# A change to a kernel

A Trainium2 kernel in raw Bass. Each change is traced through the code before it is run; then its result is given, and at the end why.

## The inputs

The reference program's inputs, by name, type and shape:

~~~text
x: float32 [2, 512, 1024]
ctx_4096: float32 [2, 1024, 1024]
L0_attn_attn_qkvw: float32 [1024, 3072]
L0_attn_attn_qkvb: float32 [3072]
L0_attn_attn_ow: float32 [1024, 1024]
L0_attn_attn_ob: float32 [1024]
L0_xattn_x1_scale: float32 [1]
L0_xattn_x1_zp: float32 [1]
L0_xattn_x2_scale: float32 [1]
L0_xattn_x2_zp: float32 [1]
L0_ffn_W_base: float32 [1024, 1024]
L0_ffn_b_base: float32 [1024]
L0_ffn_W_router: float32 [8, 1024]
L0_ffn_A: float32 [8, 16, 1024]
L0_ffn_B: float32 [8, 1024, 16]
~~~

## The kernel

This version passes the check below. Parts that the changes do not touch are left out, as marked.

~~~python
import concourse.bass as bass
from concourse import mybir
from concourse.alu_op_type import AluOpType as ALU
from contextlib import ExitStack
def decoder_layer(nc, xT, x, wqkv, qkvb, ow, ob, ctx_in, scales, wbT, bb, art, bt, out):
    f32, f32r, bf16, u32 = mybir.dt.float32, mybir.dt.float32r, mybir.dt.bfloat16, mybir.dt.uint32
    ACT = mybir.ActivationFunctionType
    AX = mybir.AxisListType.X
    P = 128
    H = x.shape[1]
    TOK = x.shape[0]
    NB = ctx_in.shape[0]
    S = TOK // NB
    KT = H // P
    HD = 32
    HPG = P // HD
    G = H // P
    QT = S // P
    NS = HPG * QT
    UNITS = G * NB
    SM_SCALE = float(HD) ** -0.5
    NE = 8
    ER = art.shape[2] - NE
    R = ER // NE
    SCALING = 32.0 / R
    EPS = 1e-5
    QMAX = 255.0
    MAGIC = 1.5 * 2.0 ** 23
    PACK_HI2, PACK_LO, SHIFT = HD, 2 * HD, 3 * HD
    NT = TOK // P
    PACK_INC = 6 * 16
    FIRST = KT - 1
    es = ExitStack()
    with es:
        KB = 1024
        base = 16512
        def at(name, off, shape, dt):
            return nc.alloc_sbuf_tensor_at(name, shape, dt, offset=base + int(off * KB))
# ... lines 39 to 41 left out
        w_hi = at("w_hi", 64, [P, 3, KT, P], f32r)
        w_lo = at("w_lo", 76, [P, 3, KT, P], f32r)
        w_raw = at("w_raw", 88, [P, 3, KT, P], f32)
# ... lines 45 to 49 left out
        kp = at("kp", 124, [P, 2, HPG, S], f32r)
# ... lines 51 to 61 left out
        bias = at("bias", 191.875, [P, G, 3], f32)
# ... lines 63 to 100 left out
        banks = [es.enter_context(nc.psum_tensor(f"bank{i}", [P, 512], f32)) for i in range(8)]
        PROJ0, PROJ1, ST0, CTX = 0, 1, 4, 6
        MAX = (2, 3, 7)
        def rows_bank(s):
            return PROJ1 if isinstance(s, int) and s == UNITS else PROJ0
        def recip_bank(s):
            if isinstance(s, int) and s >= UNITS:
                return PROJ1 if s == UNITS else MAX[2]
            return CTX
        def context_bank(u):
            return PROJ0 if isinstance(u, int) and u == UNITS - 2 else CTX
        ctx_d = nc.dram_tensor("ctx_scratch", [H, TOK], f32).ap()
        c2_d = nc.dram_tensor("c2_scratch", [NB * KT, P, H], bf16).ap()
        x2_d = nc.dram_tensor("x2_scratch", [TOK, H], f32).ap()
        r_d = nc.dram_tensor("r_scratch", [NS, P], f32).ap()
# ... lines 116 to 120 left out
        ctx_out const_ok idb_ok ctxq_in ctxq_1 ctxq_2 ctxq_ok c2_out ow_hi ow_lo wb_in const_w
        cs_mm corr_ok sc_ok
        cx_hi_ok cx_lo_ok cx7_in cx7_hi cx7_lo xr_ok a_half a_mm r1_half r1_ok st1 mv1 ve1 rstd1 nm1 x1_ok qp1 qp2 c1_ok tr_mm c1T_ok
        rs_mm b_mm k1 kc_ok x1c_ok t_ok r2_ok st2 mv2 ve2 rstd2 nm2 x2_ok
        bt_in bt_hi_ok bt_ok art_in wb_hi wb_lo_even wb_lo_odd xt_mm xt_ok xthi_ok xtlo_ok h_mm rv1 rv2 rv3 re_ok
        rw1 weights comb_ok hw_ok hwt_mm hwthi_ok hwtlo_ok c_mm c_half xb_ok r3_ok st3 mv3 ve3 rstd3 nm3
        o_ok o_first o_second r3_half passed plus_ok scale_q w_scaled""".split()
        sem = {n: es.enter_context(nc.semaphore(n)) for n in names}
        big_in = [[es.enter_context(nc.semaphore(f"big_in{b}_{k}")) for k in range(KT)] for b in range(NB)]
        c2_in = [es.enter_context(nc.semaphore(f"c2_in{b}")) for b in range(NB)]
        wv_in = es.enter_context(nc.semaphore("wv_in"))
        by_parity = {n: [es.enter_context(nc.semaphore(f"{n}_{q}")) for q in range(2)]
                     for n in ("a_in", "xr_in", "x2_in", "x2_out", "o_out")}
        packed = [es.enter_context(nc.semaphore(f"packed{j}")) for j in range(HPG)]
        block = es.enter_context(nc.Block())
        def steps_of(eng, step):
            step(0, 0, 0)
            step(1, 1, 0)
            step(2, 0, 1)
            step(3, 1, 1)
            with eng.Fori(2, G - 1) as g:
                step(2 * g, 0, g)
                step(2 * g + 1, 1, g)
            for s in range(UNITS - 2, UNITS + 2):
                step(s, s % 2, s // 2)
        def stages(s):
            if not isinstance(s, int):
                return True, True, True
            return s < UNITS, 1 <= s <= UNITS, s >= 2
        def divides(s):
            return not isinstance(s, int) or s >= 3
        def score_slot(n, second):
            return 8 + (32 * n + 14) // 15 if second else 2 + (38 * n + 14) // 15
        def wait_alone(eng, semaphore, value):
            eng.wait_ge(semaphore, value)
            eng.sem_inc(sem["passed"], 1)
        def bank(i, lo=0, hi=512):
            return banks[i][:, lo:hi]
        @block.sync
        def _(sp):
            def load_x(b, k):
                sp.dma_start(big_raw[:, k, b * S:(b + 1) * S], xT[k * P:(k + 1) * P, b * S:(b + 1) * S]).then_inc(big_in[b][k], 16)
            wq_v = wqkv.rearrange("g p a k c -> g p (a k c)")
            for k in range(KT):
                sp.dma_start(w_raw[:, 0:2, k], wqkv[0, :, 0:2, k]).then_inc(big_in[0][k], 16)
                load_x(0, k)
            sp.dma_start(bias[:, :, :], qkvb).then_inc(sem["bias_in"], 16)
            sp.dma_start(w_raw[:, 2], wqkv[0, :, 2]).then_inc(wv_in, 16)
            for k in range(KT):
                load_x(1, k)
            for n in range(4):
                sp.dma_start(sc[:, n:n + 1], scales[n].rearrange("(a n) -> a n", a=1).to_broadcast([P, 1])).then_inc(sem["const_in"], 16)
            def pack(s, par, j, which):
                rows = slice(j * HD, (j + 1) * HD)
                if which == "q":
                    parts = ((qp, 0, q_hi), (qp, PACK_HI2, q_lo), (qp, PACK_LO, q_hi))
                else:
                    parts = ((kp, 0, k_hi), (kp, PACK_HI2, k_hi), (kp, PACK_LO, k_lo))
                if not isinstance(s, int) or s >= 2:
                    sp.wait_ge(sem["st_mm"], NS * (s - 2) + QT * (j + 1))
                for dst, row, src in parts:
                    sp.dma_start(dst[row:row + HD, par, j, :].bitcast(f32), src[rows, :].bitcast(f32)).then_inc(packed[j], 16)
            def load_ow(h, projected):
                sp.wait_ge(sem["proj_done"], projected)
                for k in range(KT):
                    sp.dma_start(big_raw[:, k, h * S:(h + 1) * S], ow[k * P:(k + 1) * P, h * S:(h + 1) * S]).then_inc(big_in[h][k], 16)
            def load_c2(b):
                sp.wait_ge(sem["c2_out"], 16 * KT * (b + 1))
                sp.dma_start(c2[:, b], c2_d[b * KT:(b + 1) * KT].rearrange("k p n -> p k n")).then_inc(c2_in[b], 16)
            def store_context(u, q, gu):
                wait_alone(sp, sem["ctx_ok"], u + 1)
                sp.dma_start(ctx_d[bass.ds(gu * P, P), q * S:(q + 1) * S], ctxs[:, :]).then_inc(sem["ctx_out"], 16)
            def store_recip(u):
                wait_alone(sp, sem["r_row_ok"], u + 1)
                if not isinstance(u, int) or u >= 1:
                    wait_alone(sp, sem["r_in"], 16 * HPG * u)
                sp.dma_start(r_d, r_row[:, :]).then_inc(sem["r_out"], 16)
            def spread_recip(u):
                wait_alone(sp, sem["r_out"], 16 * (u + 1))
                if not isinstance(u, int) or u >= 1:
                    wait_alone(sp, sem["ctx_ok"], u)
                for j in range(HPG):
                    sp.dma_start(r_all[j * HD:(j + 1) * HD, :], r_heads[j:j + 1, :].to_broadcast([HD, S])).then_inc(sem["r_in"], 16)
            def step(s, par, g):
                proj, maxima, finish = stages(s)
                if proj:
                    if not isinstance(s, int) or s >= 1:
                        wait_alone(sp, sem["ctxq_ok"], s)
                    sp.dma_start(c_raw[:, :], ctx_tiles[bass.ds(s, 1)].rearrange("a p n -> (a p) n")).then_inc(sem["ctxq_in"], 16)
                if proj and par == 0 and (not isinstance(s, int) or s < UNITS - 2):
                    if isinstance(s, int) and s == 0:
                        sp.wait_ge(sem["wq_lo"], KT)
                    wait_alone(sp, sem["w_split"], 3 * (g + 1) - 1 + FIRST)
                    sp.dma_start(w_raw[:].rearrange("p a k c -> p (a k c)"), wq_v[bass.ds(g + 1, 1)].rearrange("a p n -> (a p) n")).then_inc(sem["w_in"], 16)
                if isinstance(s, int) and s == UNITS - 1:
                    load_ow(0, 3 * s)
                if divides(s) and (not isinstance(s, int) or s < UNITS):
                    store_context(s - 3, 1 - par, g - 2 + par)
                if finish:
                    store_recip(s - 2)
                if proj:
                    wait_alone(sp, sem["lo_ok"], 2 * s + 1)
                    begin = isinstance(s, int) and s == 0
                    early = range(1 if begin else HPG if isinstance(s, int) and s < 2 else 2)
                    for j in early:
                        pack(s, par, j, "q")
                if finish:
                    spread_recip(s - 2)
                if proj:
                    wait_alone(sp, sem["lo_ok"], 2 * s + 2)
                    pack(s, par, 0, "k")
                    if begin:
                        pack(s, par, 1, "q")
                    pack(s, par, 1, "k")
                    if 2 not in early:
                        pack(s, par, 2, "q")
                if maxima:
                    sp.wait_ge(sem["m_ok"], s)
                    for half in range(2):
                        sp.dma_start(qp[SHIFT + half:SHIFT + half + 1, 1 - par, :, :].rearrange("a j (t q) -> a (j t) q", q=P).bitcast(f32),
                                     m_row[:, half, :].bitcast(f32)).then_inc(sem["shift_in"], 16)
                if isinstance(s, int) and s == UNITS - 1:
                    sp.wait_ge(sem["proj_done"], 3 * UNITS)
                    load_c2(0)
                if proj:
                    pack(s, par, 2, "k")
                    if 3 not in early:
                        pack(s, par, 3, "q")
                    pack(s, par, 3, "k")
                if proj:
                    wait_alone(sp, sem["ctxq_ok"], s + 1)
                    sp.dma_start(c2_d[bass.ds(s, 1)].rearrange("a p n -> (a p) n"), c_q[:, :]).then_inc(sem["c2_out"], 16)
                if isinstance(s, int) and s == 1:
                    sp.dma_start(ob_sb[:, :], ob.rearrange("(a n) -> a n", a=1).to_broadcast([P, H])).then_inc(sem["const_w"], 16)
# ... lines 255 to 264 left out
            def load_tile(n, par, i):
                if not isinstance(n, int) or n >= 2:
                    wait_alone(sp, sem["cx_lo_ok"], n - 1)
                sp.dma_start(cx_raw[:, par], ctx_v[:, :, bass.ds(par * S + i * P, P)]).then_inc(by_parity["a_in"][par], 16)
            def load_residual(n, par, i):
                if not isinstance(n, int) or n >= 2:
                    wait_alone(sp, sem["r1_ok"], n - 1)
                sp.dma_start(xres[:, par, :], x[bass.ds(par * S + i * P, P), :]).then_inc(by_parity["xr_in"][par], 16)
            def store_x2(m, par, i):
                wait_alone(sp, sem["x2_ok"], m + 1)
                sp.dma_start(x2_d[bass.ds(par * S + i * P, P), :], qtmp[:, par, :]).then_inc(by_parity["x2_out"][par], 16)
            def load_first_tile(q):
                sp.dma_start(cx_raw[:, q, 0:KT - 1], ctx_v[:, 0:KT - 1, q * S:q * S + P]).then_inc(by_parity["a_in"][q], 16)
            def load_last_group(q):
                sp.wait_ge(sem["ctx_ok"], UNITS - 1 + q)
                sp.dma_start(cx_raw[:, q, KT - 1, :], ctxs[:, 0:P]).then_inc(sem["cx7_in"], 16)
# ... lines 281 to 300 left out
            def load_wb(k):
                sp.dma_start(wb_raw[:, bass.ds(k, 1), :].rearrange("p a n -> p (a n)"), wbT[bass.ds(k * P, P), :]).then_inc(sem["wb_in"], 16)
# ... lines 303 to 318 left out
            def load_x2(n, par, i):
                if not isinstance(n, int) or n >= 2:
                    sp.wait_ge(sem["xb_ok"], n - 1)
                    wait_alone(sp, sem["xt_mm"], n - 1)
                sp.dma_start(x2s[:, par, :], x2_d[bass.ds(par * S + i * P, P), :]).then_inc(by_parity["x2_in"][par], 16)
# ... lines 324 to 335 left out
            def store(n, par, i):
                wait_alone(sp, sem["o_ok"], n + 1)
                sp.dma_start(out[bass.ds(par * S + i * P, P), :], r3[:, par, :]).then_inc(by_parity["o_out"][par], 16)
# ... lines 339 to 361 left out
            def split_mm(dst, lhs, rhs, k, last_k, first=None):
                for n, (a, b) in enumerate(((0, 0), (0, 1), (1, 0))):
                    mm = nc.tensor.matmul(dst, lhs[a], rhs[b], start=(k == 0 and n == 0) if first is None else False,
                                          stop=(k == last_k and n == 2))
                return mm
# ... lines 367 to 371 left out
                def transpose_v():
                    pe.wait_ge(sem["vT_ok"], s)
                    pe.wait_ge(sem["lo_ok"], 2 * s)
                    if not isinstance(s, int) or s >= 2:
                        pe.wait_ge(sem["m_ok"], s - 1)
                    if isinstance(s, int) and s == 1:
                        pe.wait_ge(sem["const_ok"], 1)
                    for t in range(QT):
                        mm = nc.tensor.transpose(bank(ST0 + 1 if second else PROJ0, t * P, (t + 1) * P), vT[:, t * P:(t + 1) * P], ident[:, :])
                    mm.then_inc(sem["vt_mm"], 1)
# ... lines 382 to 389 left out
                            pe.wait_ge(sem["w_split"], k + 1)
                        elif k == 0:
                            pe.wait_ge(sem["w_split"], FIRST + 2)
                    elif k == 0:
                        pe.wait_ge(sem["w_split"], 3 * g + piece + FIRST)
# ... lines 395 to 410 left out
                        mm.then_inc(sem["proj_done"], 1)
                def score(n):
                    j, t = n // QT, n % QT
                    if t == 0:
                        pe.wait_ge(packed[j], PACK_INC * s)
                    if n >= 3:
                        pe.wait_ge(sem["sum_ok"], NS * (s - 1) + n - 2)
                    elif n == 0 and (not isinstance(s, int) or s >= 2):
                        pe.wait_ge(sem["sum_ok"], NS * (s - 1))
                    nc.tensor.matmul(bank(MAX[n % 3]), qp[0:SHIFT, 1 - par, j, t * P:(t + 1) * P],
                                     kp[0:SHIFT, 1 - par, j, :], start=True, stop=True).then_inc(sem["max_mm"], 1)
                def maxima_to_rows():
                    pe.wait_ge(sem["rowmax"], NS * s)
                    if proj:
                        pe.wait_ge(sem["lo_ok"], 2 * s + 2)
                    nc.tensor.transpose(banks[rows_bank(s)][0:NS, 0:P], m_col[:, :], ident[:, :]).then_inc(sem["m_mm"], 1)
                def recip_to_rows():
                    pe.wait_ge(sem["r_ok"], s - 1)
                    if divides(s):
                        pe.wait_ge(sem["ctx_ok"], s - 2)
                    nc.tensor.transpose(banks[recip_bank(s)][0:NS, P:2 * P], r_col[:, :], ident[:, :]).then_inc(sem["r_mm"], 1)
# ... lines 432 to 436 left out
                            pe.wait_ge(sem["plus_ok"], 1)
# ... lines 438 to 506 left out
            def column_sums(b, n):
                h, k = n // KT, n % KT
                mm = nc.tensor.matmul(bank(2 - 2 * b + h), onesb[:, :], c2[:, b, k, h * 512:(h + 1) * 512],
                                      start=(k == 0), stop=(k == KT - 1))
                if n == 2 * KT - 1:
                    mm.then_inc(sem["cs_mm"], 1)
# ... lines 513 to 532 left out
            def transpose_c1(m):
                pe.wait_ge(sem["c1_ok"], m + 1)
                if not isinstance(m, int) or m >= 1:
                    pe.wait_ge(sem["c1T_ok"], m)
                c1p = banks[4][:, :].bitcast(bf16)
                for k in range(KT):
                    mm = nc.tensor.transpose(c1p[:, k * P:(k + 1) * P], c1[:, k * P:(k + 1) * P], identb[:, :])
                mm.then_inc(sem["tr_mm"], 1)
# ... lines 541 to 553 left out
            def tail_step(n, par):
                out_project(n, par, 0)
                out_project(n, par, 1)
                if not isinstance(n, int) or n >= 1:
                    context_product(n - 1, 1 - par)
# ... lines 559 to 563 left out
            def transpose_x2(n, par, i):
                pe.wait_ge(by_parity["x2_in"][par], 16 * (i + 1))
                if not isinstance(n, int) or n >= 1:
                    pe.wait_ge(sem["xt_ok"], n)
                for k in range(KT):
                    mm = nc.tensor.transpose(bank(6 + k // 4, (k % 4) * P, (k % 4 + 1) * P), x2s[:, par, k * P:(k + 1) * P], ident[:, :])
                mm.then_inc(sem["xt_mm"], 1)
            def hidden(n):
                pe.wait_ge(sem["xt_ok"], n + 1)
                if isinstance(n, int) and n == 0:
                    pe.wait_ge(sem["art_in"], 16)
                    pe.wait_ge(sem["c1T_ok"], NT - 1)
                else:
                    pe.wait_ge(sem["hw_ok"], n)
                for k in range(KT):
                    mm = nc.tensor.matmul(banks[4][:, 0:ER + NE], x2T[:, k, :], art_sb[:, k, :], start=(k == 0), stop=(k == KT - 1))
                mm.then_inc(sem["h_mm"], 1)
# ... lines 581 to 596 left out
            def transpose_hw(n):
                pe.wait_ge(sem["hw_ok"], n + 1)
                if not isinstance(n, int) or n >= 1:
                    pe.wait_ge(sem["hwtlo_ok"], n)
                    if isinstance(n, int) and n == 1:
                        pe.wait_ge(sem["kc_ok"], NT)
                else:
                    pe.wait_ge(sem["kc_ok"], NT - 1)
                nc.tensor.transpose(banks[5][:, 0:P], hw[:, :], ident[:, :]).then_inc(sem["hwt_mm"], 1)
            def experts(n, par, halves=(0, 1)):
                pe.wait_ge(sem["hwtlo_ok"], n + 1)
                if isinstance(n, int) and n == 0:
                    pe.wait_ge(sem["bt_ok"], 1)
                for h in halves:
                    cols = slice(h * 512, (h + 1) * 512)
                    mm = split_mm(bank(2 * par + h), (hwT_hi[:, :], hwT_lo[:, :]), (bt_hi[:, cols], bt_lo[:, cols]), 0, 0, first=False)
                mm.then_inc(sem["c_mm" if h else "c_half"], 1)
# ... lines 614 to 634 left out
        def _(act):
            def split_x(b, ks):
                cols = slice(b * S, (b + 1) * S)
                for k in ks:
                    act.wait_ge(big_in[b][k], 32 - 16 * b)
                    nc.scalar.activation(big_hi[:, k, cols], big_raw[:, k, cols], ACT.Identity).then_inc(sem["x_hi_ok"], 1)
            split_x(0, range(KT))
            act.wait_ge(sem["scale_q"], 1)
            def round_ow(h, k):
                cols = slice(h * S, (h + 1) * S)
                act.wait_ge(big_in[h][k], 48 - 16 * h)
                nc.scalar.activation(big_hi[:, k, cols], big_raw[:, k, cols], ACT.Identity).then_inc(sem["ow_hi"], 1)
            def step(s, par, g):
                proj, maxima, finish = stages(s)
                prev = not isinstance(s, int) or s >= 1
                def exp_scores(i):
                    j, t = i // QT, i % QT
                    act.wait_ge(sem["st_mm"], NS * (s - 2) + i + 1)
                    if i == 0 and (not isinstance(s, int) or s >= 3):
                        act.wait_ge(sem["pv_mm"], s - 2)
                    nc.scalar.activation(probs[:, j, t, :], bank(ST0 + i % 2), ACT.Exp).then_inc(sem["exp_ok"], 1)
                def exp_sum(n):
                    act.wait_ge(sem["rowmax"], NS * (s - 1) + n + 1)
                    nc.scalar.activation(bank(MAX[n % 3]), bank(MAX[n % 3]), ACT.Exp, bias=m_col[:, n:n + 1],
                                         accum_out=l_col[:, 1 - par, n:n + 1]).then_inc(sem["sum_ok"], 1)
                done = 0
                for q in range(3, 3 * NS + 3):
                    if finish and q % 3 == 0:
                        exp_scores(q // 3 - 1)
                    if maxima and done < NS and q == (score_slot(done, isinstance(s, int) and s == 1) + 3 if proj else 3 * done + 3):
                        exp_sum(done)
                        done += 1
                    if isinstance(s, int) and s == 0 and q in (16, 33):
                        split_x(1, range(5) if q == 16 else range(5, KT))
                    if isinstance(s, int) and s == UNITS - 1 and q % 3 == 0 and q // 3 > NS - KT:
                        round_ow(0, q // 3 - 1 - (NS - KT))
                    if isinstance(s, int) and s == UNITS + 1 and q == 21:
                        split_first_tile(0)
                    if isinstance(s, int) and s == UNITS + 1 and q == 39:
                        split_last_group(0)
                if proj:
                    act.wait_ge(sem["proj_done"], 3 * s + 3)
                    if prev:
                        wait_alone(act, sem["vt_mm"], s)
                    nc.scalar.activation(vT[:, :], bank(PROJ1 if prev else ST0), ACT.Identity,
                                         bias=bias[:, bass.ds(g, 1), 2:3].rearrange("p a b -> p (a b)")).then_inc(sem["vT_ok"], 1)
            step(0, 0, 0)
            step(1, 1, 0)
            step(2, 0, 1)
# ... lines 684 to 690 left out
            def split_first_tile(q):
                act.wait_ge(sem["st_mm"], NS * (UNITS - 1 + q))
                act.wait_ge(by_parity["a_in"][q], 16)
                nc.scalar.activation(cx_hi[q][:, 0:KT - 1].rearrange("p k c -> p (k c)"),
                                     cx_raw[:, q, 0:KT - 1].rearrange("p k c -> p (k c)"), ACT.Identity).then_inc(sem["cx_hi_ok"], 1)
            def split_last_group(q):
                act.wait_ge(sem["cx7_in"], 16 * (q + 1))
                nc.scalar.activation(cx_hi[q][:, KT - 1, :], cx_raw[:, q, KT - 1, :], ACT.Identity).then_inc(sem["cx7_hi"], 1)
            step(UNITS + 1, 1, G)
            def split_cx(n, par, i):
                act.wait_ge(by_parity["a_in"][par], 16 * (i + 1))
                if not isinstance(n, int) or n >= 2:
                    act.wait_ge(sem["a_mm"], n - 1)
                nc.scalar.activation(cx_hi[par][:].rearrange("p k c -> p (k c)"), cx_raw[:, par].rearrange("p k c -> p (k c)"), ACT.Identity).then_inc(sem["cx_hi_ok"], 1)
            def copy_c1T(m, q):
                act.wait_ge(sem["tr_mm"], m + 1)
                nc.scalar.activation(c1T[:, q].rearrange("p k c -> p (k c)"), banks[4][:, :].bitcast(bf16), ACT.Copy).then_inc(sem["c1T_ok"], 1)
            def scale_product(m, q):
                act.wait_ge(sem["b_mm"], m + 1)
                act.wait_ge(sem["kc_ok"], m + 1)
                for h in range(2):
                    last = nc.scalar.activation(qtmp[:, q, h * 512:(h + 1) * 512], bank(2 + h), ACT.Identity,
                                                scale=sc[:, 5:6], bias=kcol[:, 1:2])
                last.then_inc(sem["t_ok"], 1)
            def normalise(row, dst, r, wait, done, n):
                act.wait_ge(sem[wait], n + 1)
                nc.scalar.activation(dst, r, ACT.Identity, scale=mv[:, row, 2:3], bias=mv[:, row, 3:4]).then_inc(sem[done], 1)
            def round_wb(h, k):
                cols = slice(h * 512, (h + 1) * 512)
                nc.scalar.activation(big_hi[:, k, cols], wb_raw[:, k, cols], ACT.Identity).then_inc(sem["wb_hi"], 1)
            def copy_x2T(n, par):
                act.wait_ge(sem["xt_mm"], n + 1)
                if not isinstance(n, int) or n >= 1:
                    act.wait_ge(sem["h_mm"], n)
                    act.wait_ge(sem["xtlo_ok"], n)
                for h in range(2):
                    mm = nc.scalar.activation(x2T[:, 4 * h:4 * h + 4, :].rearrange("p k c -> p (k c)"), bank(6 + h), ACT.Copy)
                mm.then_inc(sem["xt_ok"], 1)
            def exp_logits(n):
                act.wait_ge(sem["rv3"], n + 1)
                nc.scalar.activation(rt[:, 8:16], rt[:, 0:8], ACT.Exp, bias=rt[:, 16:17]).then_inc(sem["re_ok"], 1)
            def tail_step(n, par, i):
                prev = not isinstance(n, int) or n >= 1
# ... lines 734 to 754 left out
                if not isinstance(n, int) or n >= 2:
                    act.wait_ge(by_parity["x2_out"][par], 16 * i)
                nc.scalar.activation(qtmp[:, par, :], x1s[:, par, :], ACT.Identity, scale=sc[:, 4:5], bias=sc[:, 1:2]).then_inc(sem["qp1"], 1)
                if last:
                    for k in range(2, KT):
# ... lines 760 to 774 left out
            def last_step(n, par, more):
# ... lines 776 to 785 left out
                if not more:
                    nc.scalar.activation(r3[:, par, 0:512], r3[:, par, 0:512], ACT.Identity, scale=mv[:, 0, 2:3], bias=mv[:, 0, 3:4]).then_inc(sem["o_first"], 1)
                    return
                nc.scalar.activation(r3[:, par, :], r3[:, par, :], ACT.Identity, scale=mv[:, 0, 2:3], bias=mv[:, 0, 3:4]).then_inc(sem["o_ok"], 1)
            last_step(0, 0, True)
            last_step(1, 1, True)
            with act.Fori(1, NT // 2 - 1) as i:
                last_step(2 * i, 0, True)
                last_step(2 * i + 1, 1, True)
            last_step(NT - 2, 0, True)
            last_step(NT - 1, 1, False)
        @block.gpsimd
        def _(pool):
            def split_w(g_next, piece, done):
                if done is None:
                    pool.wait_ge(wv_in, 16)
                else:
                    pool.wait_ge(sem["w_in"], 16 * g_next)
                if done is not None:
                    wait_alone(pool, sem["proj_done"], done)
                if piece == 0:
                    nc.gpsimd.tensor_scalar(w_raw[:, 0], w_raw[:, 0], SM_SCALE, 0.0, ALU.mult, ALU.add).then_inc(sem["w_scaled"], 1)
                    wait_alone(pool, sem["w_scaled"], g_next)
                nc.gpsimd.tensor_scalar(w_hi[:, piece], w_raw[:, piece], 1.0, 0.0, ALU.mult, ALU.add).then_inc(sem["w_hi_ok"], 1)
                pool.wait_ge(sem["w_hi_ok"], 3 * g_next + piece + FIRST)
                nc.gpsimd.tensor_tensor(w_lo[:, piece], w_raw[:, piece], w_hi[:, piece].bitcast(f32), ALU.subtract).then_inc(sem["w_split"], 1)
            def split_first_wk(k):
                pool.wait_ge(big_in[0][k], 32)
                nc.gpsimd.tensor_scalar(w_hi[:, 1, k], w_raw[:, 1, k], 1.0, 0.0, ALU.mult, ALU.add).then_inc(sem["w_hi_ok"], 1)
                pool.wait_ge(sem["w_hi_ok"], k + 1)
                nc.gpsimd.tensor_tensor(w_lo[:, 1, k], w_raw[:, 1, k], w_hi[:, 1, k].bitcast(f32), ALU.subtract).then_inc(sem["w_split"], 1)
            nc.gpsimd.memset(ident[:, :], 0.0).then_inc(sem["idb_ok"], 1)
            nc.gpsimd.memset(onesb[:, :], 1.0).then_inc(sem["idb_ok"], 1)
            nc.gpsimd.memset(consts[:, 0:1], -0.5).then_inc(sem["idb_ok"], 1)
            nc.gpsimd.iota(iota[:, :], [[1, NE]], channel_multiplier=0, allow_small_or_imprecise_dtypes=True).then_inc(sem["idb_ok"], 1)
            pool.wait_ge(sem["idb_ok"], 4)
            nc.gpsimd.affine_select(out=ident[:, :], in_=ident[:, :], compare_op=ALU.not_equal, fill=1.0,
                                    base=0, pattern=[[-1, P]], channel_multiplier=1).then_inc(sem["idb_ok"], 1)
            pool.wait_ge(sem["idb_ok"], 5)
            nc.gpsimd.tensor_copy(identb[:, :], ident[:, :]).then_inc(sem["const_ok"], 1)
            for k in range(KT):
                split_first_wk(k)
            split_w(0, 2, None)
            def step(s, par, g):
                proj, maxima, finish = stages(s)
                split = proj and par == 1 and (not isinstance(s, int) or s < UNITS - 1)
                if proj:
                    wait_alone(pool, sem["ctxq_in"], 16 * (s + 1))
                    if isinstance(s, int) and s == 0:
                        pool.wait_ge(sem["sc_ok"], 3)
                    nc.gpsimd.tensor_scalar(c_raw[:, :], c_raw[:, :], sc[:, 6:7], sc[:, 3:4], ALU.mult, ALU.add).then_inc(sem["ctxq_1"], 1)
                if split:
                    split_w(g + 1, 0, 3 * s + 1)
                    split_w(g + 1, 1, 3 * s + 2)
                    split_w(g + 1, 2, 3 * s + 3)
            steps_of(pool, step)
            def residual(par, i):
                pool.wait_ge(by_parity["xr_in"][par], 16 * (i + 1))
                nc.gpsimd.tensor_tensor(xres[:, par, :], xres[:, par, :], ob_sb[:, :], ALU.add).then_inc(sem["xr_ok"], 1)
            def rstd(ve, ok, n, row):
                pool.wait_ge(sem[ve], n)
                nc.gpsimd.tensor_tensor(mv[:, row, 2:3], mv[:, row, 1:2], consts[:, 0:1], ALU.pow).then_inc(sem[ok], 1)
            def split_wb(h, k):
                cols = slice(h * 512, (h + 1) * 512)
                pool.wait_ge(sem["wb_hi"], h * KT + k + 1)
                nc.gpsimd.tensor_tensor(big_lo[:, k, cols], wb_raw[:, k, cols], big_hi[:, k, cols].bitcast(f32), ALU.subtract).then_inc(sem["wb_lo_odd"], 1)
            def tail_step(n, par, i):
                more = not isinstance(n, int) or n < NT
                prev = not isinstance(n, int) or n >= 1
                if more:
                    if isinstance(n, int) and n == 0:
                        pool.wait_ge(sem["const_w"], 16)
                    residual(par, i)
                last = isinstance(n, int) and n == NT - 1
                if prev:
                    q = 1 - par
                    if isinstance(n, int) and n == 1:
                        pool.wait_ge(sem["corr_ok"], NB)
                    pool.wait_ge(sem["qp1"], n)
                    nc.gpsimd.tensor_tensor(x1s[:, q, :], x1s[:, q, :], corr[:, q, :], ALU.add).then_inc(sem["x1c_ok"], 1)
                if last:
                    split_wb(0, 1)
# ... lines 868 to 886 left out
            def last_step(n, par, i):
                pool.wait_ge(by_parity["x2_in"][par], 16 * (i + 1))
                if not isinstance(n, int) or n >= 2:
                    pool.wait_ge(sem["r3_ok"], n - 1)
                nc.gpsimd.tensor_tensor(xb[:, par, :], x2s[:, par, :], bb_sb[:, :], ALU.add).then_inc(sem["xb_ok"], 1)
                if isinstance(n, int) and n == 0:
                    tail_step(NT, 0, NT // 2)
                rstd("ve3", "rstd3", n + 1, 0)
            pool.wait_ge(sem["bt_in"], 32)
            last_step(0, 0, 0)
            last_step(1, 1, 0)
# ... lines 898 to 901 left out
        def _(dve):
            def split_wq(k):
                dve.wait_ge(big_in[0][k], 32)
                nc.vector.tensor_scalar(w_hi[:, 0, k], w_raw[:, 0, k], SM_SCALE, None, ALU.mult).then_inc(sem["wq_hi"], 1)
                dve.wait_ge(sem["wq_hi"], k + 1)
                nc.vector.scalar_tensor_tensor(w_lo[:, 0, k], w_raw[:, 0, k], SM_SCALE, w_hi[:, 0, k].bitcast(f32),
                                               ALU.mult, ALU.subtract).then_inc(sem["wq_lo"], 1)
            def split_x(b, ks):
                cols = slice(b * S, (b + 1) * S)
                for k in ks:
                    if b == 0:
                        split_wq(k)
                    dve.wait_ge(sem["x_hi_ok"], b * KT + k + 1)
                    nc.vector.tensor_tensor(big_lo[:, k, cols], big_raw[:, k, cols], big_hi[:, k, cols].bitcast(f32), ALU.subtract).then_inc(sem["x_lo_ok"], 1)
            split_x(0, range(KT))
            dve.wait_ge(sem["bias_in"], 16)
            nc.vector.tensor_scalar(bias[:, :, 0], bias[:, :, 0], SM_SCALE, None, ALU.mult).then_inc(sem["scale_q"], 1)
            dve.wait_ge(sem["scale_q"], 1)
            def quant_constants():
                dve.wait_ge(sem["const_in"], 16 * 4)
                nc.vector.reciprocal(sc[:, 4:5], sc[:, 0:1])
                nc.vector.reciprocal(sc[:, 6:7], sc[:, 2:3])
                nc.vector.tensor_scalar(sc[:, 5:6], sc[:, 0:1], sc[:, 2:3], None, ALU.mult)
                nc.vector.tensor_scalar(sc[:, 7:8], sc[:, 1:2], 0.0, QMAX, ALU.max, ALU.min)
                nc.vector.tensor_scalar(sc[:, 8:9], sc[:, 3:4], 0.0, QMAX, ALU.max, ALU.min).then_inc(sem["sc_ok"], 1)
                dve.wait_ge(sem["sc_ok"], 1)
                nc.vector.tensor_scalar(sc[:, 7:9], sc[:, 7:9], MAGIC, -MAGIC, ALU.add, ALU.add).then_inc(sem["sc_ok"], 1)
                dve.wait_ge(sem["sc_ok"], 2)
                nc.vector.tensor_tensor(sc[:, 9:10], sc[:, 7:8], sc[:, 1:2], ALU.subtract)
                nc.vector.tensor_tensor(sc[:, 10:11], sc[:, 8:9], sc[:, 3:4], ALU.subtract).then_inc(sem["sc_ok"], 1)
                dve.wait_ge(sem["sc_ok"], 3)
                for n in range(2):
                    last = nc.vector.tensor_scalar(consts[:, 1 + n:2 + n], sc[:, 7 + n:8 + n], MAGIC, None, ALU.add)
                last.then_inc(sem["sc_ok"], 1)
                dve.wait_ge(sem["sc_ok"], 4)
            def split_ow(h, k):
                cols = slice(h * S, (h + 1) * S)
                dve.wait_ge(sem["ow_hi"], h * KT + k + 1)
                nc.vector.tensor_tensor(big_lo[:, k, cols], big_raw[:, k, cols], big_hi[:, k, cols].bitcast(f32), ALU.subtract).then_inc(sem["ow_lo"], 1)
            def divide(u):
                dve.wait_ge(sem["r_in"], 16 * HPG * (u + 1))
                dve.wait_ge(sem["pv_mm"], u + 1)
                if not isinstance(u, int) or u >= 1:
                    dve.wait_ge(sem["ctx_out"], 16 * u)
                nc.vector.tensor_tensor(ctxs[:, :], bank(context_bank(u)), r_all[:, :], ALU.mult).then_inc(sem["ctx_ok"], 1)
            def invert_sums(u, q):
                dve.wait_ge(sem["sum_ok"], NS * (u + 1))
                if not isinstance(u, int) or u >= 1:
                    dve.wait_ge(sem["r_mm"], u)
                nc.vector.reciprocal(r_col[:, :], l_col[:, q]).then_inc(sem["r_ok"], 1)
            def copy_recip(u):
                dve.wait_ge(sem["r_mm"], u + 1)
                if not isinstance(u, int) or u >= 1:
                    dve.wait_ge(sem["r_out"], 16 * u)
                nc.vector.tensor_copy(r_row[:, :], banks[recip_bank(u + 2)][0:NS, P:2 * P]).then_inc(sem["r_row_ok"], 1)
            def step(s, par, g):
                proj, maxima, finish = stages(s)
                begin = isinstance(s, int) and s == 0
                def low(piece):
                    hi, lo = ((q_hi, q_lo), (k_hi, k_lo))[piece]
                    wait_alone(dve, sem["proj_done"], 3 * s + piece + 1)
                    if not isinstance(s, int) or s >= 1:
                        for h in range(HPG):
                            wait_alone(dve, packed[h], PACK_INC * s)
                    nc.vector.tensor_scalar(hi[:, :], bank(PROJ1 if piece == 0 else PROJ0),
                                            bias[:, bass.ds(g, 1), piece:piece + 1].rearrange("p a b -> p (a b)"), None, ALU.add).then_inc(sem["hi_ok"], 1)
                    wait_alone(dve, sem["hi_ok"], 2 * s + piece + 1)
                    nc.vector.scalar_tensor_tensor(lo[:, :], bank(PROJ1 if piece == 0 else PROJ0),
                                                   bias[:, bass.ds(g, 1), piece:piece + 1].rearrange("p a b -> p (a b)"),
                                                   hi[:, :].bitcast(f32), ALU.add, ALU.subtract).then_inc(sem["lo_ok"], 1)
                def clip_context():
                    dve.wait_ge(sem["ctxq_1"], s + 1)
                    if not isinstance(s, int) or s >= 1:
                        dve.wait_ge(sem["c2_out"], 16 * s)
                    nc.vector.tensor_scalar(c_raw[:, :], c_raw[:, :], 0.0, QMAX, ALU.max, ALU.min).then_inc(sem["ctxq_2"], 1)
                def round_context():
                    dve.wait_ge(sem["ctxq_2"], s + 1)
                    nc.vector.tensor_scalar(c_q[:, :], c_raw[:, :], MAGIC, consts[:, 2:3], ALU.add, ALU.subtract).then_inc(sem["ctxq_ok"], 1)
                second = isinstance(s, int) and s == 1
                def copy_v():
                    dve.wait_ge(sem["vt_mm"], s)
                    if not isinstance(s, int) or s >= 3:
                        dve.wait_ge(sem["pv_mm"], s - 2)
                    nc.vector.tensor_copy(v_nat[:, 1 - par].rearrange("p t c -> p (t c)"), bank(ST0 + 1 if second else PROJ0)).then_inc(sem["v_ok"], 1)
                if maxima and not second:
                    copy_v()
# ... lines 988 to 991 left out
                for n in range(NS):
# ... lines 993 to 995 left out
                            dve.wait_ge(sem["m_mm"], s - 1)
                        nc.vector.reduce_max(m_col[:, n:n + 1], bank(MAX[n % 3]), AX, negate=True).then_inc(sem["rowmax"], 1)
                    if second and n == 4:
                        copy_v()
                    if finish and n == 2:
                        copy_recip(s - 2)
                    if begin and n == 5:
                        split_x(1, range(5))
                    if proj and n in (5, 11):
                        low(0 if n == 5 else 1)
                    if proj and n == 8 and not begin:
                        clip_context()
                    if begin and n == 11:
                        split_x(1, range(5, KT))
                    if proj and n == 13 and not begin:
                        round_context()
                if begin:
                    quant_constants()
                    clip_context()
                    round_context()
                    nc.vector.memset(kp[SHIFT:SHIFT + 2, :, :, :].bitcast(f32), 1.0).then_inc(sem["plus_ok"], 1)
                if maxima:
                    dve.wait_ge(sem["m_mm"], s)
                    if not isinstance(s, int) or s >= 2:
                        dve.wait_ge(sem["shift_in"], 32 * (s - 1))
                    nc.vector.tensor_copy(m_row[:, 0, :], banks[rows_bank(s)][0:NS, 0:P]).then_inc(sem["m_hi_ok"], 1)
                    dve.wait_ge(sem["m_hi_ok"], s)
                    nc.vector.tensor_tensor(m_row[:, 1, :], banks[rows_bank(s)][0:NS, 0:P], m_row[:, 0, :].bitcast(f32), ALU.subtract).then_inc(sem["m_ok"], 1)
            step(0, 0, 0)
            step(1, 1, 0)
# ... lines 1026 to 1033 left out
            def column_correction(b):
                dve.wait_ge(sem["cs_mm"], b + 1)
                for h in range(2):
                    last = nc.vector.tensor_scalar(corr[:, b, h * 512:(h + 1) * 512], bank(2 - 2 * b + h), sc[:, 9:10], sc[:, 5:6], ALU.mult, ALU.mult)
                last.then_inc(sem["corr_ok"], 1)
            def split_first_tile(q):
                dve.wait_ge(sem["cx_hi_ok"], q + 1)
                nc.vector.tensor_tensor(cx_lo[q][:, 0:KT - 1], cx_raw[:, q, 0:KT - 1], cx_hi[q][:, 0:KT - 1].bitcast(f32), ALU.subtract).then_inc(sem["cx_lo_ok"], 1)
            def split_last_group(q):
                dve.wait_ge(sem["cx7_hi"], q + 1)
                nc.vector.tensor_tensor(cx_lo[q][:, KT - 1, :], cx_raw[:, q, KT - 1, :], cx_hi[q][:, KT - 1, :].bitcast(f32), ALU.subtract).then_inc(sem["cx7_lo"], 1)
            for k in range(2):
                split_ow(0, k)
# ... lines 1047 to 1059 left out
            def split_cx(n, par):
                dve.wait_ge(sem["cx_hi_ok"], n + 1)
                nc.vector.tensor_tensor(cx_lo[par][:, :], cx_raw[:, par], cx_hi[par][:, :].bitcast(f32), ALU.subtract).then_inc(sem["cx_lo_ok"], 1)
            def stats(r, row, n, a, b, c):
                for h in range(2):
                    last = nc.vector.bn_stats(st[:, row, h, :], r[:, h * 512:(h + 1) * 512])
                last.then_inc(sem[a], 1)
                aggregate(row, n, a, b, c)
            def aggregate(row, n, a, b, c):
                wait_alone(dve, sem[a], n)
                nc.vector.bn_aggr(mv[:, row, 0:2], st[:, row].rearrange("p a b -> p (a b)")).then_inc(sem[b], 1)
                dve.wait_ge(sem[b], n)
                nc.vector.tensor_scalar(mv[:, row, 1:2], mv[:, row, 1:2], EPS, None, ALU.add).then_inc(sem[c], 1)
            def minus_mean(row, n, ok, done):
                dve.wait_ge(sem[ok], n)
                nc.vector.tensor_scalar(mv[:, row, 3:4], mv[:, row, 0:1], mv[:, row, 2:3], -1.0, ALU.mult, ALU.mult).then_inc(sem[done], 1)
            def row_correction(m):
                dve.wait_ge(sem["rs_mm"], m + 1)
                nc.vector.tensor_scalar(kcol[:, 0:1], banks[5][:, 0:1], sc[:, 10:11], sc[:, 11:12], ALU.mult, ALU.add).then_inc(sem["k1"], 1)
                dve.wait_ge(sem["k1"], m + 1)
                nc.vector.tensor_scalar(kcol[:, 1:2], kcol[:, 0:1], sc[:, 5:6], None, ALU.mult).then_inc(sem["kc_ok"], 1)
            def add_product(m, q):
                dve.wait_ge(sem["t_ok"], m + 1)
                dve.wait_ge(sem["x1c_ok"], m + 1)
                nc.vector.tensor_tensor(x1s[:, q, :], x1s[:, q, :], qtmp[:, q, :], ALU.add).then_inc(sem["r2_ok"], 1)
            def product_stats(m, q):
                dve.wait_ge(sem["r2_ok"], m + 1)
                stats(x1s[:, q, :], 1, m + 1, "st2", "mv2", "ve2")
            def split_wb(h, k):
                cols = slice(h * 512, (h + 1) * 512)
                dve.wait_ge(sem["wb_hi"], h * KT + k + 1)
                nc.vector.tensor_tensor(big_lo[:, k, cols], wb_raw[:, k, cols], big_hi[:, k, cols].bitcast(f32), ALU.subtract).then_inc(sem["wb_lo_even"], 1)
            def split_x2T(n, par):
                dve.wait_ge(sem["xt_ok"], n + 1)
                if not isinstance(n, int) or n >= 2:
                    dve.wait_ge(sem["c_mm"], n - 1)
                nc.vector.tensor_copy(x2T_hi[par][:].rearrange("p k c -> p (k c)"), x2T[:].rearrange("p k c -> p (k c)")).then_inc(sem["xthi_ok"], 1)
                dve.wait_ge(sem["xthi_ok"], n + 1)
                nc.vector.tensor_tensor(x2T_lo[par][:, :, :], x2T[:, :, :], x2T_hi[par][:, :, :].bitcast(f32), ALU.subtract).then_inc(sem["xtlo_ok"], 1)
            def route(n):
                logits = banks[4][:, ER:ER + NE]
# ... lines 1101 to 1126 left out
            def split_hw(n):
                dve.wait_ge(sem["hwt_mm"], n + 1)
                if not isinstance(n, int) or n >= 1:
                    dve.wait_ge(sem["c_mm"], n)
                nc.vector.tensor_copy(hwT_hi[:, :], banks[5][:, 0:P]).then_inc(sem["hwthi_ok"], 1)
                dve.wait_ge(sem["hwthi_ok"], n + 1)
                nc.vector.tensor_tensor(hwT_lo[:, :], banks[5][:, 0:P], hwT_hi[:, :].bitcast(f32), ALU.subtract).then_inc(sem["hwtlo_ok"], 1)
# ... lines 1134 to 1211 left out
                    dve.wait_ge(sem["o_ok"], n)
# ... lines 1213 to 1226 left out
                nc.vector.tensor_scalar(r3[:, par, 512:1024], r3[:, par, 512:1024], mv[:, 0, 2:3], mv[:, 0, 3:4], ALU.mult, ALU.add).then_inc(sem["o_second"], 1)
# ... lines 1228 to 1238 left out
def kernel(x, ctx_4096, L0_attn_attn_qkvw, L0_attn_attn_qkvb, L0_attn_attn_ow, L0_attn_attn_ob,
# ... lines 1240 to 1244 left out
    P = 128
    B, S, H = x.shape
    G = H // P
# ... lines 1248 to 1261 left out
    E, R, _ = L0_ffn_A.shape
# ... lines 1263 to 1266 left out
    aps = [nc.dram_tensor(f"in_{n}", a.shape, mybir.dt.from_np(a.dtype), kind="ExternalInput").ap() for n, a in arrays.items()]
    out = nc.dram_tensor("out", (B * S, H), mybir.dt.float32, kind="ExternalOutput").ap()
# ... lines 1269 to 1272 left out
~~~

## The check

Each version is built for the chip and then run in the instruction-level simulator with its race detector on. The run must end, and the outputs must be finite and agree with the reference within bounds. A version can fail by a data race, a semaphore race, a deadlock, NaN or inf, wrong values, a read of memory that it has not written, or a refusal by the build. The simulator fills memory that was never written with NaN and refuses most reads of bytes that still belong to an earlier tile.

## Change 1, to the kernel above

~~~diff
--- before.py
+++ after.py
@@ -124,7 +124,7 @@
         rs_mm b_mm k1 kc_ok x1c_ok t_ok r2_ok st2 mv2 ve2 rstd2 nm2 x2_ok
         bt_in bt_hi_ok bt_ok art_in wb_hi wb_lo_even wb_lo_odd xt_mm xt_ok xthi_ok xtlo_ok h_mm rv1 rv2 rv3 re_ok
         rw1 weights comb_ok hw_ok hwt_mm hwthi_ok hwtlo_ok c_mm c_half xb_ok r3_ok st3 mv3 ve3 rstd3 nm3
-        o_ok o_first o_second r3_half passed plus_ok scale_q w_scaled""".split()
+        wv_hi o_ok o_first o_second r3_half passed plus_ok scale_q w_scaled""".split()
         sem = {n: es.enter_context(nc.semaphore(n)) for n in names}
         big_in = [[es.enter_context(nc.semaphore(f"big_in{b}_{k}")) for k in range(KT)] for b in range(NB)]
         c2_in = [es.enter_context(nc.semaphore(f"c2_in{b}")) for b in range(NB)]
@@ -150,7 +150,7 @@
         def divides(s):
             return not isinstance(s, int) or s >= 3
         def score_slot(n, second):
-            return 8 + (32 * n + 14) // 15 if second else 2 + (38 * n + 14) // 15
+            return 6 + (34 * n + 14) // 15 if second else 2 + (38 * n + 14) // 15
         def wait_alone(eng, semaphore, value):
             eng.wait_ge(semaphore, value)
             eng.sem_inc(sem["passed"], 1)
@@ -164,7 +164,8 @@
             for k in range(KT):
                 sp.dma_start(w_raw[:, 0:2, k], wqkv[0, :, 0:2, k]).then_inc(big_in[0][k], 16)
                 load_x(0, k)
-            sp.dma_start(bias[:, :, :], qkvb).then_inc(sem["bias_in"], 16)
+                if k == 0:
+                    sp.dma_start(bias[:, :, :], qkvb).then_inc(sem["bias_in"], 16)
             sp.dma_start(w_raw[:, 2], wqkv[0, :, 2]).then_inc(wv_in, 16)
             for k in range(KT):
                 load_x(1, k)
@@ -207,11 +208,14 @@
                     if not isinstance(s, int) or s >= 1:
                         wait_alone(sp, sem["ctxq_ok"], s)
                     sp.dma_start(c_raw[:, :], ctx_tiles[bass.ds(s, 1)].rearrange("a p n -> (a p) n")).then_inc(sem["ctxq_in"], 16)
-                if proj and par == 0 and (not isinstance(s, int) or s < UNITS - 2):
-                    if isinstance(s, int) and s == 0:
+                begin = isinstance(s, int) and s == 0
+                def load_w():
+                    if begin:
                         sp.wait_ge(sem["wq_lo"], KT)
                     wait_alone(sp, sem["w_split"], 3 * (g + 1) - 1 + FIRST)
                     sp.dma_start(w_raw[:].rearrange("p a k c -> p (a k c)"), wq_v[bass.ds(g + 1, 1)].rearrange("a p n -> (a p) n")).then_inc(sem["w_in"], 16)
+                if proj and not begin and par == 0 and (not isinstance(s, int) or s < UNITS - 2):
+                    load_w()
                 if isinstance(s, int) and s == UNITS - 1:
                     load_ow(0, 3 * s)
                 if divides(s) and (not isinstance(s, int) or s < UNITS):
@@ -220,7 +224,6 @@
                     store_recip(s - 2)
                 if proj:
                     wait_alone(sp, sem["lo_ok"], 2 * s + 1)
-                    begin = isinstance(s, int) and s == 0
                     early = range(1 if begin else HPG if isinstance(s, int) and s < 2 else 2)
                     for j in early:
                         pack(s, par, j, "q")
@@ -232,6 +235,8 @@
                     if begin:
                         pack(s, par, 1, "q")
                     pack(s, par, 1, "k")
+                    if begin:
+                        load_w()
                     if 2 not in early:
                         pack(s, par, 2, "q")
                 if maxima:
@@ -639,7 +644,8 @@
                     act.wait_ge(big_in[b][k], 32 - 16 * b)
                     nc.scalar.activation(big_hi[:, k, cols], big_raw[:, k, cols], ACT.Identity).then_inc(sem["x_hi_ok"], 1)
             split_x(0, range(KT))
-            act.wait_ge(sem["scale_q"], 1)
+            act.wait_ge(wv_in, 16)
+            nc.scalar.activation(w_hi[:, 2].rearrange("p k c -> p (k c)"), w_raw[:, 2].rearrange("p k c -> p (k c)"), ACT.Identity).then_inc(sem["wv_hi"], 1)
             def round_ow(h, k):
                 cols = slice(h * S, (h + 1) * S)
                 act.wait_ge(big_in[h][k], 48 - 16 * h)
@@ -674,6 +680,8 @@
                         split_last_group(0)
                 if proj:
                     act.wait_ge(sem["proj_done"], 3 * s + 3)
+                    if not prev:
+                        act.wait_ge(sem["scale_q"], 1)
                     if prev:
                         wait_alone(act, sem["vt_mm"], s)
                     nc.scalar.activation(vT[:, :], bank(PROJ1 if prev else ST0), ACT.Identity,
@@ -797,17 +805,13 @@
         @block.gpsimd
         def _(pool):
             def split_w(g_next, piece, done):
-                if done is None:
-                    pool.wait_ge(wv_in, 16)
-                else:
-                    pool.wait_ge(sem["w_in"], 16 * g_next)
-                if done is not None:
-                    wait_alone(pool, sem["proj_done"], done)
+                pool.wait_ge(sem["w_in"], 16 * g_next)
+                wait_alone(pool, sem["proj_done"], done)
                 if piece == 0:
                     nc.gpsimd.tensor_scalar(w_raw[:, 0], w_raw[:, 0], SM_SCALE, 0.0, ALU.mult, ALU.add).then_inc(sem["w_scaled"], 1)
                     wait_alone(pool, sem["w_scaled"], g_next)
                 nc.gpsimd.tensor_scalar(w_hi[:, piece], w_raw[:, piece], 1.0, 0.0, ALU.mult, ALU.add).then_inc(sem["w_hi_ok"], 1)
-                pool.wait_ge(sem["w_hi_ok"], 3 * g_next + piece + FIRST)
+                pool.wait_ge(sem["w_hi_ok"], 3 * g_next + piece + FIRST - 1)
                 nc.gpsimd.tensor_tensor(w_lo[:, piece], w_raw[:, piece], w_hi[:, piece].bitcast(f32), ALU.subtract).then_inc(sem["w_split"], 1)
             def split_first_wk(k):
                 pool.wait_ge(big_in[0][k], 32)
@@ -825,7 +829,11 @@
             nc.gpsimd.tensor_copy(identb[:, :], ident[:, :]).then_inc(sem["const_ok"], 1)
             for k in range(KT):
                 split_first_wk(k)
-            split_w(0, 2, None)
+            pool.wait_ge(sem["wv_hi"], 1)
+            nc.gpsimd.tensor_tensor(w_lo[:, 2], w_raw[:, 2], w_hi[:, 2].bitcast(f32), ALU.subtract).then_inc(sem["w_split"], 1)
+            pool.wait_ge(sem["w_split"], FIRST + 2)
+            nc.gpsimd.memset(kp[SHIFT:SHIFT + 2, :, :, :].bitcast(f32), 1.0).then_inc(sem["plus_ok"], 1)
+            pool.wait_ge(sem["plus_ok"], 1)
             def step(s, par, g):
                 proj, maxima, finish = stages(s)
                 split = proj and par == 1 and (not isinstance(s, int) or s < UNITS - 1)
@@ -969,12 +977,12 @@
                     nc.vector.scalar_tensor_tensor(lo[:, :], bank(PROJ1 if piece == 0 else PROJ0),
                                                    bias[:, bass.ds(g, 1), piece:piece + 1].rearrange("p a b -> p (a b)"),
                                                    hi[:, :].bitcast(f32), ALU.add, ALU.subtract).then_inc(sem["lo_ok"], 1)
-                def clip_context():
+                def clip_context(s):
                     dve.wait_ge(sem["ctxq_1"], s + 1)
                     if not isinstance(s, int) or s >= 1:
                         dve.wait_ge(sem["c2_out"], 16 * s)
                     nc.vector.tensor_scalar(c_raw[:, :], c_raw[:, :], 0.0, QMAX, ALU.max, ALU.min).then_inc(sem["ctxq_2"], 1)
-                def round_context():
+                def round_context(s):
                     dve.wait_ge(sem["ctxq_2"], s + 1)
                     nc.vector.tensor_scalar(c_q[:, :], c_raw[:, :], MAGIC, consts[:, 2:3], ALU.add, ALU.subtract).then_inc(sem["ctxq_ok"], 1)
                 second = isinstance(s, int) and s == 1
@@ -999,21 +1007,20 @@
                         copy_v()
                     if finish and n == 2:
                         copy_recip(s - 2)
-                    if begin and n == 5:
-                        split_x(1, range(5))
                     if proj and n in (5, 11):
                         low(0 if n == 5 else 1)
                     if proj and n == 8 and not begin:
-                        clip_context()
+                        clip_context(s)
                     if begin and n == 11:
-                        split_x(1, range(5, KT))
+                        split_x(1, range(KT))
+                    if second and n == 2:
+                        clip_context(0)
+                    if second and n == 3:
+                        round_context(0)
                     if proj and n == 13 and not begin:
-                        round_context()
+                        round_context(s)
                 if begin:
                     quant_constants()
-                    clip_context()
-                    round_context()
-                    nc.vector.memset(kp[SHIFT:SHIFT + 2, :, :, :].bitcast(f32), 1.0).then_inc(sem["plus_ok"], 1)
                 if maxima:
                     dve.wait_ge(sem["m_mm"], s)
                     if not isinstance(s, int) or s >= 2:
~~~

### Trace

1. Hunks in order.
 - Semaphore `wv_hi` is added.
 - `score_slot` for `second` becomes 6 + (34n+14)//15.
 - The `bias` DMA moves to just after k = 0.
 - For step 0, SP's `w_raw` reload becomes `load_w()` and moves behind `pack(s, par, 1, "k")`. `begin` moves up.
 - ACT drops its `scale_q` wait before the steps, waits `wv_in`, and writes `w_hi[:, 2]` with `wv_hi`. The `scale_q` wait returns in step 0 before `vT`.
 - Pool's `split_w` loses its `done is None` branch, and its `w_hi_ok` threshold drops by 1.
 - Pool subtracts `w_lo[:, 2]` after `wv_hi`, then does the `kp[96:98]` memset with `plus_ok`.
 - DVE's `clip_context` and `round_context` take `s`, and context 0 is handled in step 1 at n = 2 and n = 3. `split_x(1)` runs whole at n = 11 of step 0. The memset leaves DVE.

2. Does `wv_hi` exhaust the semaphores? The Trainium skill's overview page gives 256 per core, and some of them are reserved. The exact total cannot be formed, but one more is small growth.

3. V weights: who writes and reads? The DMA fills `w_raw[:, 2]` and raises `wv_in` to 16. ACT waits on that, reads it, writes `w_hi[:, 2]` and raises `wv_hi` to 1. Pool waits `wv_hi` ≥ 1, then reads both. Pool no longer waits `wv_in` itself, but ACT's increment comes on completion of an instruction that followed that wait, so the order carries. PE waits `w_split` ≥ `FIRST + 2` = 9 for V, which comes from Pool's subtraction, after ACT's write. The operand is [128, 1024] in SBUF, fp32 to f32r with Identity, the same kind as `big_hi`. Legal and ordered.

4. Counts with KT = 8, FIRST = 7. `split_first_wk` raises `w_hi_ok` to 8 and `w_split` to 8. V now raises `w_split` to 9 and leaves `w_hi_ok` at 8. The first `split_w(1, 0, 4)` raises `w_hi_ok` to 9 and waits 3 + 0 + 7 − 1 = 9. Piece 1 makes 10 and waits 10; piece 2 makes 11 and waits 11. For g_next = 2, piece 0 makes 12 and waits 6 + 7 − 1 = 12. All exact. `w_split` is unchanged: 9 at the end of group 0, so SP's 3·1 − 1 + 7 = 9 still fits.

5. Can `load_w()` in step 0 overwrite `w_raw` under a reader? Its readers are DVE `split_wq` (closed by `wq_lo` ≥ 8), Pool's K splits, ACT's V read and Pool's V subtraction. `w_split` ≥ 9 covers the last three, ACT's through `wv_hi`. Does the late place starve Pool? Pool needs `w_in` ≥ 16 only in step 1, at `split_w(1, ...)`. SP reaches `load_w` after `lo_ok` ≥ 2, which DVE's `low(1)` provides with no need of group 1. For later even steps the call remains at the old place with the old condition, because only `begin` is excluded there.

6. ACT without the early `scale_q` wait: what did it protect? The only printed ACT use of `bias` in the steps is the `vT` bias column 2. The new wait stands in step 0 directly before it. `scale_q` is raised by DVE after `bias_in` ≥ 16, so the DMA is covered. `split_x(1)` on ACT reads `big_raw` under its own `big_in[1][k]`. Nothing printed loses cover. The `bias` DMA is only issued earlier.

7. `kp[96:98]` on Pool: packs write rows 0 to 31, 32 to 63 and 64 to 95, and `score` reads `kp[0:SHIFT]`, rows 0 to 95. Disjoint. PE still waits `plus_ok` ≥ 1. Pool writing SBUF at partition 96 is an ordinary memset. Could another startup buffer share bytes 124 to 140 KiB? The neighbouring `at` lines are partly left out; the printed `w_raw` ends at 100. That is left without a guess.

8. DVE step 0: `low(0)` at n = 5, `low(1)` at n = 11, then all eight `split_x(1)`. They wait `x_hi_ok` 9 to 16, produced by ACT at q = 16 and 33 of its step 0. Those ACT instructions wait only on DMAs, and ACT's intervening V rounding waits on `wv_in`, also a plain load. No cycle. The x_lo values for batch 1 serve unit 1, after DVE step 0.

9. Does moving context 0 into step 1 deadlock SP? SP's step 0 ends with a wait for `ctxq_ok` ≥ 1. DVE gives it in step 1 at n = 3, which needs the maxima n = 0 to 3. With S = 512, QT = 4, all four belong to j = 0, so PE needs `packed[0]` ≥ 96: three q and three k parts. SP issues these, and every other pack of step 0, before the `ctxq_ok` wait. `score(3)` needs `sum_ok` ≥ 1, which ACT gives from `rowmax`, also independent of SP. `clip_context(0)` needs `ctxq_1` ≥ 1: Pool waits `ctxq_in` ≥ 16 (SP's first act in step 0) and `sc_ok` ≥ 3 (`quant_constants`, end of DVE step 0). It resolves.

10. Then context 1: SP step 1 waits `ctxq_ok` ≥ 1 and reloads `c_raw`, after `round_context(0)` read it. Pool raises `ctxq_1` to 2. DVE at n = 8 waits 2 and `c2_out` ≥ 16, from the store that SP issues at the end of step 0. `round_context(1)` at n = 13 rewrites `c_q` after that store has landed. Increments stay 1, 2, 3 in order. `consts[:, 2:3]` is covered by DVE's own `sc_ok` ≥ 4. `low(0)` in step 1 waits all `packed[h]` ≥ 96, again issued before SP's context wait.

11. Slots in step 1: new n = 0, 1, 2 give 6, 9, 11; n = 8 gives 25; n = 9 gives 27; n = 15 gives 6 + 524//15 = 40, the old end. On ACT, q = slot + 3 runs from 9 to 43, inside 3 to 50, and each is distinct, so all 16 sums run. Could a score block PE ahead of what DVE awaits? DVE holds at n = 4 for `vt_mm`; with five maxima done, scores through 7 may pass and 8 would stall, now at slot 25 against 26. At n = 5 it holds for `proj_done` 4, and score 9 at slot 27 would stall. At n = 11 it holds for 5, and score 15 at slot 40 would stall. The projection thirds should end near 16 and 32, but the interleaving and the place of `transpose_v` are partly left out. The stalling thresholds barely moved, so no printed line shows a cycle.

12. Removed waits: Pool's `wv_in` and its `w_hi_ok` wait for the V weights are replaced through `wv_hi`; ACT's early `scale_q` is replaced by the late one. Pool's extra waits on `w_split` ≥ 9 and `plus_ok` ≥ 1 are met by its own preceding instructions. All nested calls now pass their argument, `s` or 0, and `begin` exists before every use.

13. Weighing: no fault follows from the printed lines. The riskiest access is the late `c_raw`/`c_q` handling of unit 0, closed by `wait_alone(sp, sem["ctxq_ok"], s)` and `dve.wait_ge(sem["c2_out"], 16 * s)`. What remains is a stall in the hidden PE interleaving, or an unseen overlap of `kp`. The forecast is a pass.

Verdict before the run: it passes the check (chance of passing: 87 in 100).

### Result

The version passed the check. It also gave the right result on a Trainium2 chip.

## Why change 1 passed

A near version failed with a data race:

~~~text
RaceCondition: Serialization hazard (Pool instruction with Q7 core 6 writing SBUF partitions 96-111 then Pool instruction with Q7 core 0 writing SBUF partitions 96-111): the earlier instruction is Pool instruction #28 and engine Pool is only synchronized with Pool instructions through #26 when the current instruction issues; two Q7 cores both reading, or both writing, the same 16 SBUF partitions at the same time can corrupt data and hang the Pool engine (seen on trn2 hardware). Make the Pool engine wait for the earlier instruction's completion before it issues the current one.
Earlier instruction:
[cut]
~~~

From that version to this one:

~~~diff
--- before.py
+++ after.py
@@ -832,5 +832,7 @@
             pool.wait_ge(sem["wv_hi"], 1)
             nc.gpsimd.tensor_tensor(w_lo[:, 2], w_raw[:, 2], w_hi[:, 2].bitcast(f32), ALU.subtract).then_inc(sem["w_split"], 1)
+            pool.wait_ge(sem["w_split"], FIRST + 2)
             nc.gpsimd.memset(kp[SHIFT:SHIFT + 2, :, :, :].bitcast(f32), 1.0).then_inc(sem["plus_ok"], 1)
+            pool.wait_ge(sem["plus_ok"], 1)
             def step(s, par, g):
                 proj, maxima, finish = stages(s)
~~~

The likeliest place to break was the moved `memset(kp[SHIFT:SHIFT + 2, ...])`, with `SHIFT` = 96. The rule, from the message: two Q7 cores writing the same 16 SBUF partitions need a completion wait between their Pool instructions. Cores are counted from the operand's start partition. The preceding `tensor_tensor` on `w_lo[:, 2]` starts at 0, so core 6 covers 96–111; the memset starts at 96, so core 0 does. The Trainium skill's GPSIMD page says consecutive Pool instructions do not synchronise the cores.

`pool.wait_ge(sem["w_split"], FIRST + 2)` closes this: eight K splits plus V make 9, and `FIRST + 2` is 9, so the subtraction has completed. `pool.wait_ge(sem["plus_ok"], 1)` then does the same before step 0's `tensor_scalar` on `c_raw`, which starts at partition 0.

The near version lacks exactly these two waits. Its message has core 6, then core 0, on 96–111, which fits the subtraction followed by the memset; the pair is likely, since the message prints ids, not code lines. That run stops at the first pair, so the need for the second wait alone is not run. In the kernel before the change the memset was `nc.vector.memset`, so no Pool core took part.

The trace in hindsight. The forecast was right, but the deciding hazard was never reached. Step 7 is false at "Pool writing SBUF at partition 96 is an ordinary memset": its core 0 takes 96–111, which core 6 takes in the subtraction before it. Step 12 saw both new waits but only asked whether they can be met, not what they order. Step 13 is false in calling the `c_raw`/`c_q` handling "The riskiest access"; the near run puts it at the memset. The other counts hold when recomputed: thresholds 9, 10, 11, 12 and slots 6, 9, 11, 25, 27, 40. Steps 7 and 11 rested partly on left-out lines; the pass settles their doubts about a `kp` overlap and a PE stall for the simulator, and the chip run gave the right result.

To carry over. When an instruction moved to Pool starts at a partition other than its Pool neighbours' start, map the cores of each from its own start, and look for a completion wait both before and after it.
